# A change to a kernel

A Trainium2 kernel in Tile. Each change is traced through the code before it is run; then its result is given, and at the end why.

## The inputs

From the reference program:

~~~python
kernel_name = 'mk_xattn_seq_d1_seqx_r2_d3dc25'
_drawn_inputs = setup_inputs
def setup_inputs(seed: int=0):
    np.random.seed(seed)
    _w = jnp.asarray
    def _rec_inputs():
        import jax
        import jax.numpy as jnp
        _rk = jax.random.key(seed)
        x = -0.0003929 + 0.9999 * jax.random.normal(jax.random.fold_in(_rk, 1), (8, 512, 1024), jnp.float32)
        _lenS = 512 - jax.random.randint(jax.random.fold_in(_rk, 7), (8,), 0, max(1, 512 // 4) + 1, jnp.int32)
        _lenS2 = 512 - jax.random.randint(jax.random.fold_in(_rk, 8), (8,), 0, max(1, 512 // 4) + 1, jnp.int32)
        _ctx_2048P = jax.random.normal(jax.random.fold_in(_rk, 11), (8, 16, 1024), jnp.float32)
        _ctx_2048c = jax.random.dirichlet(jax.random.fold_in(_rk, 511), 0.3 * jnp.ones((16,), jnp.float32), (8, 512))
        _ctx_2048t = jnp.einsum('bsk,bkd->bsd', _ctx_2048c, _ctx_2048P)
        _ctx_2048t = _ctx_2048t * jax.lax.rsqrt(jnp.mean(jnp.square(_ctx_2048t)) + 1e-12) * 0.953939
        ctx_2048 = 2.81802e-05 + 1.00001 * (_ctx_2048t + 0.3 * jax.random.normal(jax.random.fold_in(_rk, 611), (8, 512, 1024), jnp.float32))
        return (x, ctx_2048)
    x, ctx_2048 = _rec_inputs()
    def _L0_xattn_setup():
        import jax, jax.numpy as jnp
        import numpy as np
        B, C1, C2, N = (8, 512, 512, 1024)
        D = C2 // 8
        key = jax.random.key(seed)
        ks = jax.random.split(key, 8)
        s1 = 1.0 / np.sqrt(C1)
        s2 = 1.0 / np.sqrt(C2)
        return {'x1': jax.random.normal(ks[0], (B, C1, N), jnp.float32), 'x2': jax.random.normal(ks[1], (B, C2, N), jnp.float32), 'Wq': jax.random.uniform(ks[2], (D, C1), jnp.float32, -s1, s1), 'bq': jax.random.uniform(ks[3], (D,), jnp.float32, -s1, s1), 'Wk': jax.random.uniform(ks[4], (D, C2), jnp.float32, -s2, s2), 'bk': jax.random.uniform(ks[5], (D,), jnp.float32, -s2, s2), 'Wv': jax.random.uniform(ks[6], (C1, C2), jnp.float32, -s2, s2), 'bv': jax.random.uniform(ks[7], (C1,), jnp.float32, -s2, s2)}
    _L0_xattn_all = _L0_xattn_setup()
    _L0_xattn_in = {k: v for k, v in _L0_xattn_all.items() if k in ('Wq', 'bq', 'Wk', 'bk', 'Wv', 'bv')}
    del _L0_xattn_all
    return {'x': x, 'ctx_2048': ctx_2048, 'L0_xattn_Wq': _L0_xattn_in['Wq'], 'L0_xattn_bq': _L0_xattn_in['bq'], 'L0_xattn_Wk': _L0_xattn_in['Wk'], 'L0_xattn_bk': _L0_xattn_in['bk'], 'L0_xattn_Wv': _L0_xattn_in['Wv'], 'L0_xattn_bv': _L0_xattn_in['bv']}
def setup_inputs(seed=0):
    import zlib
    import numpy as np
    out = dict(_drawn_inputs(seed))
    spreads = {}
    factors = {'L0_xattn_bq': 2.746, 'L0_xattn_bk': 8.0}
    for name, (base, spread) in spreads.items():
        noise = np.random.default_rng([zlib.crc32(name.encode()), seed]).standard_normal(out[name].shape)
        drawn = base * np.exp(spread * noise) if base else spread * noise
        out[name] = jnp.asarray(drawn.astype(out[name].dtype))
    for name, factor in factors.items():
        out[name] = (out[name] * factor).astype(out[name].dtype)
    return out
~~~

## The kernel

This version passes the check below.

~~~python
from contextlib import ExitStack
import concourse.bass as bass
import concourse.tile as tile
from concourse import mybir
from concourse.bass import ts
from concourse.bass_isa import ReduceOp
from concourse._compat import with_exitstack
F32 = mybir.dt.float32
AF = mybir.ActivationFunctionType
ALU = mybir.AluOpType
@with_exitstack
def kernel_body(
    ctx: ExitStack,
    tc: tile.TileContext,
    x1: bass.AP,
    x2: bass.AP,
    x2T: bass.AP,
    wqk: bass.AP,
    bqk: bass.AP,
    wvT: bass.AP,
    bv: bass.AP,
    out: bass.AP,
):
    nc = tc.nc
    P = 128
    B, C, N = x1.shape
    D = wqk.shape[3]
    CT = C // P
    H = 512
    MH = N // P // 2
    WARM = 12
    lo, hi = slice(0, D), slice(D, 2 * D)
    const = ctx.enter_context(tc.tile_pool(name="const", bufs=1))
    sb = ctx.enter_context(tc.tile_pool(name="sb", bufs=1))
    dram = ctx.enter_context(
        tc.tile_pool(name="dram", bufs=2, space=bass.MemoryType.DRAM)
    )
    ps_s = ctx.enter_context(
        tc.tile_pool(name="ps_s", bufs=2, space=bass.MemoryType.PSUM)
    )
    ps_a = ctx.enter_context(
        tc.tile_pool(name="ps_a", bufs=1, space=bass.MemoryType.PSUM)
    )
    wqk_sb = const.tile([P, 2, CT, D], F32, name="wqk_sb")
    bqk_sb = const.tile([P, 2], F32, name="bqk_sb")
    wq_sb, wk_sb = wqk_sb[:, 0], wqk_sb[:, 1]
    bq_sb, bk_sb = bqk_sb[:, 0:1], bqk_sb[:, 1:2]
    bv_sb = const.tile([P, CT], F32, name="bv_sb")
    w = {
        k: const.tile([P, 2, C // 2], F32, name=f"w_{k}")
        for k in ("11", "12", "21", "22", "S1", "S2", "S4")
    }
    def load_values():
        for r in range(2):
            for k in range(2):
                nc.sync.dma_start(w[f"{r + 1}{k + 1}"], wvT[r, k])
    def left_sums(a, *ks):
        for k in ks:
            if k == "S3":
                nc.vector.tensor_tensor(a["21"], a["11"], a["21"], ALU.subtract)
                a["S3"] = a["21"]
            elif k == "S4":
                nc.vector.tensor_tensor(a[k], a["12"], a["S2"], ALU.subtract)
            else:
                x, y = {"S1": ("21", "22"), "S2": ("11", "S1")}[k]
                nc.vector.tensor_tensor(a[k], a[x], a[y], ALU.subtract)
    def value_sums(*ks):
        for k in ks:
            out, x, y, op = {
                "S1": ("S1", "21", "22", ALU.add),
                "S2": ("S2", "S1", "11", ALU.subtract),
                "S3": ("21", "11", "21", ALU.subtract),
                "S4": ("S4", "12", "S2", ALU.subtract),
            }[k]
            nc.vector.tensor_tensor(w[out], w[x], w[y], op)
        w["S3"] = w["21"]
    class Batch:
        def __init__(self, b):
            self.b = b
            self.a, self.e, self.t, self.y, self.o = {}, {}, {}, {}, {}
            self.mx, self.top, self.den, self.few, self.rden, self.row = {}, {}, {}, {}, {}, {}
            self.tmp, self.bank = {}, {}
            self.inner = {}
    def load_x(s, x):
        s.x = sb.tile([P, CT, N], F32, tag="x", name=f"x_{s.b}_{x.tensor.name}")
        for c in range(CT):
            nc.sync.dma_start(s.x[:, c, :], x[s.b, ts(c, P), :])
    def load_a(s, *ks):
        for k in ks:
            s.a[k] = sb.tile(
                [P, MH, C // 2], F32, tag=f"a{k}", name=f"a{k}_{s.b}", bufs=1 + (k[0] == "2")
            )
            nc.sync.dma_start(s.a[k], x2T[s.b, int(k[0]) - 1, int(k[1]) - 1])
    def sum_a(s, *ks):
        for k in ks:
            if k != "S3":
                s.a[k] = sb.tile([P, MH, C // 2], F32, tag=f"a{k}", name=f"a{k}_{s.b}")
        left_sums(s.a, *ks)
    def begin_s1(s):
        s.a["S1"] = sb.tile([P, MH, C // 2], F32, tag="aS1", name=f"aS1_{s.b}")
        nc.scalar.mul(s.a["S1"], s.a["22"], -1.0)
    def end_s1(s):
        nc.gpsimd.dma_start(s.a["S1"], x2T[s.b, 1, 0], accum_op=ALU.add)
    def negate(s, k):
        if k == "S2":
            s.a[k] = sb.tile([P, MH, C // 2], F32, tag="aS2", name=f"aS2_{s.b}")
        else:
            s.a[k] = s.a["21"]
        nc.scalar.mul(s.a[k], s.a["S1" if k == "S2" else "21"], -1.0)
    def add_11(s, k):
        nc.gpsimd.dma_start(s.a[k], x2T[s.b, 0, 0], accum_op=ALU.add)
    def project(s, nm, w_sb, bank=None):
        if bank:
            ps = ps_a.tile([P, H], F32, tag=bank, name=f"ps_{nm}_{s.b}")
        else:
            ps = ps_s.tile([P, 2, H], F32, tag="sc", name=f"ps_{nm}_{s.b}")[:, 0, :]
        for c in range(CT):
            for h, r in ((0, lo), (1, hi)):
                nc.tensor.matmul(
                    ps[r, :],
                    w_sb[:, c, :],
                    s.x[:, c, ts(h, H)],
                    start=(c == 0),
                    stop=(c == CT - 1),
                )
        return ps
    def queries(s, bank=None):
        ps = project(s, "q", wq_sb, bank)
        s.q = sb.tile([P, N], F32, tag="q", name=f"q_{s.b}", bufs=2)
        def evict():
            halves = ((0, lo, hi), (1, hi, lo))
            for h, r, o in halves:
                nc.scalar.activation(
                    s.q[r, ts(h, H)], ps[r, :], AF.Identity, bias=bq_sb[r, :]
                )
            for h, r, o in halves:
                nc.sync.dma_start(s.q[o, ts(h, H)], s.q[r, ts(h, H)])
        return evict
    def keys(s, bank=None):
        ps = project(s, "k", wk_sb, bank)
        s.k = sb.tile([P, H], F32, tag="k", name=f"k_{s.b}", bufs=2)
        nc.scalar.activation(s.k, ps, AF.Identity, bias=bk_sb)
    def scores(s, h, i, bank=None):
        if i == 0:
            s.e[h] = sb.tile([P, 2, MH, H], F32, tag=f"e{h}", name=f"e_{s.b}_{h}")
        e = s.e[h]
        if bank:
            whole = None
            ps = [
                ps_a.tile([P, H], F32, tag=f"{bank}{g}", name=f"ps_s{bank}{g}_{s.b}_{h}_{i}")
                for g in range(2)
            ]
        else:
            whole = ps_s.tile([P, 2, H], F32, tag="sc", name=f"ps_s_{s.b}_{h}_{i}")
            ps = [whole[:, g, :] for g in range(2)]
        for g, r in ((0, lo), (1, hi)):
            nc.tensor.matmul(
                ps[g], s.k[r, ts(i, P)], s.q[r, ts(h, H)], start=True, stop=True
            )
        def copy(*halves):
            if bank:
                for g in halves or range(2):
                    nc.scalar.copy(e[:, g, i, :], ps[g])
            else:
                nc.scalar.copy(e[:, :, i, :], whole)
        copy.ps = ps
        return copy
    def fold(s, h, i, kind, op):
        e = s.e[h]
        if i == 1:
            s.mx[h] = sb.tile([P, 2, H], F32, tag="fold", name=f"{kind}_{s.b}_{h}", bufs=2)
        f = s.mx[h]
        nc.vector.tensor_tensor(f, e[:, :, 0, :] if i == 1 else f, e[:, :, i, :], op)
    def folds(s, h, kind, op):
        for i in range(1, MH):
            fold(s, h, i, kind, op)
            yield
    def fold_halves(s, h, op):
        f = s.mx[h]
        nc.vector.tensor_tensor(f[:, 0, :], f[:, 0, :], f[:, 1, :], op)
    def highest(s, h, halves=True):
        if halves:
            fold_halves(s, h, ALU.max)
        s.top[h] = sb.tile([P, H], F32, tag="top", name=f"top_{s.b}_{h}", bufs=2)
        nc.gpsimd.partition_all_reduce(s.top[h], s.mx[h][:, 0, :], P, ReduceOp.max)
    def total(s, h):
        fold_halves(s, h, ALU.add)
        spread_total(s, h)
    def total_1(s):
        t = s.t["T3"]
        s.mx[1] = sb.tile([P, 2, H], F32, tag="fold", name=f"sum_{s.b}_1", bufs=2)
        nc.vector.tensor_tensor(s.mx[1], t[:, 0:2, :], t[:, 2:4, :], ALU.add)
        total(s, 1)
    def spread_total(s, h):
        s.den[h] = sb.tile([P, H], F32, tag="den", name=f"den_{s.b}_{h}", bufs=2)
        nc.gpsimd.partition_all_reduce(s.den[h], s.mx[h][:, 0, :], P, ReduceOp.add)
        s.few[h] = sb.tile([P, H // P], F32, tag="few", name=f"few_{s.b}_{h}", bufs=2)
        nc.gpsimd.dma_start(
            s.few[h], s.den[h][0:1, :].rearrange("o (p f) -> o p f", p=P)
        )
    def invert(s, h):
        nc.vector.reciprocal(s.few[h], s.few[h])
        s.row[h] = row = dram.tile([1, H], F32, tag="row", name=f"row_{s.b}_{h}")
        nc.gpsimd.dma_start(row.rearrange("o (p f) -> (o p) f", p=P), s.few[h])
    def spread(s, h):
        s.rden[h] = s.den[h]
        nc.gpsimd.dma_start(s.rden[h], s.row[h].broadcast_to([P, H]))
    def shares(s, h):
        invert(s, h)
        spread(s, h)
    def first_exponentials(s, g, i):
        e = s.e[0][:, g, i, :]
        nc.vector.tensor_tensor(e, e, s.top[0], ALU.subtract)
        nc.scalar.activation(e, e, AF.Exp)
    def lower(s, h, i):
        e = s.e[h][:, :, i, :]
        top = s.top[h].unsqueeze(1).to_broadcast([P, 2, H])
        nc.vector.tensor_tensor(e, e, top, ALU.subtract)
    def lowers(s, h, of, to):
        for i in range(of, to):
            lower(s, h, i)
            yield
    def exponential(s, h, i):
        e = s.e[h][:, :, i, :]
        nc.scalar.activation(e, e, AF.Exp)
    def exponentials(s, h, i):
        lower(s, h, i)
        exponential(s, h, i)
    def right_sums(t, k):
        x, y = {"T1": ("12", "11"), "T2": ("T1", "22"), "T3": ("22", "12")}[k]
        nc.vector.tensor_tensor(t[k], t[x], t[y], ALU.subtract if k == "T1" else ALU.add)
    def open_t(s):
        for n in ("T1", "T2"):
            s.t[n] = sb.tile([P, MH, H], F32, tag=f"e{n}", name=f"e{n}_{s.b}")
        e0, e1 = s.e[0], s.e[1]
        s.t |= {"11": e0[:, 0], "12": e1[:, 0], "21": e0[:, 1], "22": e1[:, 1]}
        s.t["T3"] = s.t["12"]
    def copy_t4(s):
        s.t["T4"] = t4 = sb.tile([P, MH, H], F32, tag="eT4", name=f"eT4_{s.b}")
        for i in (0, 2):
            nc.scalar.mul(t4[:, i : i + 2, :], s.t["21"][:, i : i + 2, :], -1.0)
    def add_t4(s):
        t4 = s.t["T4"]
        for i in (0, 2):
            nc.gpsimd.dma_start(t4[:, i : i + 2, :], s.t["T2"][:, i : i + 2, :], accum_op=ALU.add)
    def sum_t3(s, i):
        t3 = s.t["T3"][:, i : i + 2, :]
        nc.gpsimd.dma_start(t3, s.t["22"][:, i : i + 2, :], accum_op=ALU.add)
    def copy_u1(s, j):
        if j == 0:
            s.tmp[1] = sb.tile([P, 2, H], F32, tag="yT1", name=f"uy1_{s.b}")
        nc.scalar.copy(s.tmp[1][:, j, :], s.bank["a", j])
    def sum_e(s, *ks):
        order = [(k, i) for i in (0, 2) for k in ks]
        for k, i in order if s.b == 0 else sorted(order):
            right_sums({n: v[:, i : i + 2, :] for n, v in s.t.items()}, k)
    def half_sums(s, i, *ks):
        for k in ks:
            right_sums({n: v[:, i : i + 2, :] for n, v in s.t.items()}, k)
    def parts_6(s, k0):
        if k0 == 0:
            for j in range(2):
                s.bank["a", j] = s.bank["a", j]
        for j in range(2):
            ps = s.bank["a", j]
            for k in (k0, k0 + 1):
                nc.tensor.matmul(
                    ps, s.a["S2"][:, k, ts(j, P)], s.t["T2"][:, k, :], start=False, stop=False, skip_group_check=True
                )
            if k0:
                if j == 0:
                    s.tmp[6] = sb.tile([P, 2, H], F32, tag="u6", name=f"uy6_{s.b}")
                nc.scalar.copy(s.tmp[6][:, j, :], ps)
    def keys_parts(s):
        ps = ps_s.tile([P, 2, H], F32, tag="sc", name=f"ps_k_{s.b}")[:, 0, :]
        s.k = sb.tile([P, H], F32, tag="k", name=f"k_{s.b}", bufs=2)
        def add(*tiles):
            for c in tiles:
                for h, r in ((0, lo), (1, hi)):
                    nc.tensor.matmul(
                        ps[r, :], wk_sb[:, c, :], s.x[:, c, ts(h, H)], start=(c == 0), stop=(c == CT - 1)
                    )
            if c == CT - 1:
                nc.scalar.activation(s.k, ps, AF.Identity, bias=bk_sb)
        return add
    def sum_y(s, k):
        y = s.y
        if k == "T2":
            for n in ("T1", "T2", "T4"):
                y[n] = sb.tile([P, 2, H], F32, tag=f"y{n}", name=f"y{n}_{s.b}")
            nc.vector.tensor_tensor(y["T2"], y["11"], y["T3"], ALU.add)
        else:
            nc.vector.tensor_tensor(y[k], y["22" if k == "T1" else "21"], y["T2"], ALU.subtract)
    def iter_t4(s):
        sum_y(s, "T4")
        yield
    HALVES = left, right = slice(0, H // 2), slice(H // 2, H)
    MULT = {
        1: ("11", "11", "a", True),
        2: ("12", "21", "c", True),
        6: ("S2", "T2", "a", False),
        7: ("S3", "T3", "c", True),
        5: ("S1", "T1", "a", False),
        3: ("S4", "22", "a", False),
        4: ("22", "T4", "c", False),
    }
    def o_bank(s, bank):
        return {"a": "c", "c": "a"}.get(bank, bank) if s.b == B - 1 else bank
    def multiply(s, stage, i, left, right, n_k, last=False, hook=None, rows=range(2)):
        ka, kb, bank, opens = MULT[i]
        if stage == "o":
            bank = o_bank(s, bank)
            if i == 2:
                bank, opens = "p", False
        for j in rows:
            if opens:
                s.bank[bank, j] = ps_a.tile(
                    [P, H], F32, tag=f"{bank}{j}", name=f"ps_{stage}{bank}{j}_{s.b}_{i}"
                )
            ps = s.bank[bank, j]
            for n in HALVES if last and j else (slice(0, H),):
                for k in range(n_k):
                    nc.tensor.matmul(
                        ps[:, n],
                        left[ka][:, k, ts(j, P)],
                        right[kb][:, k, n],
                        start=opens and k == 0,
                        stop=i in (2, 3, 4) and k == n_k - 1,
                        skip_group_check=True,
                    )
            if i in (1, 6, 5):
                if j == 0:
                    s.tmp[i] = sb.tile([P, 2, H], F32, tag=f"u{i}", name=f"u{stage}{i}_{s.b}")
                nc.scalar.copy(s.tmp[i][:, j, :], ps)
                if hook and j == 0:
                    hook()
    def multiply_o1(s):
        for j in range(2):
            s.bank["p", j] = ps = ps_s.tile([P, 2, H], F32, tag="sc", name=f"ps_o1{j}_{s.b}")[:, 0, :]
            for k in range(2):
                nc.tensor.matmul(
                    ps, w["11"][:, k, ts(j, P)], s.y["11"][:, k, :], start=k == 0, stop=False, skip_group_check=True
                )
            bank = o_bank(s, "a")
            s.bank[bank, j] = a = ps_a.tile([P, H], F32, tag=f"{bank}{j}", name=f"ps_o{bank}{j}_{s.b}_1")
            nc.scalar.copy(a, ps)
    LEFT = (
        ("S3", "11", "21", ALU.subtract),
        ("S1", "21", "22", ALU.add),
        ("S2", "11", "S1", ALU.subtract),
        ("S4", "12", "S2", ALU.add),
    )
    def weave(*streams):
        streams = list(streams)
        while streams:
            for stream in list(streams):
                if next(stream, "end") == "end":
                    streams.remove(stream)
    def left_stream(s, i, x, tag):
        v = {f"{p + 1}{q + 1}": x[:, ts(q, MH // 2), ts(p, P)] for p in range(2) for q in range(2)}
        sums = sb.tile([P, 4, MH // 2, P], F32, tag=tag, name=f"aI{i}_{s.b}")
        s.inner[i] = v
        for z, (k, x, y, op) in enumerate(LEFT):
            v[k] = sums[:, z]
            nc.vector.tensor_tensor(v[k], v[x], v[y], op)
            yield
    def inner_left(s, i, x, tag):
        weave(left_stream(s, i, x, tag))
    def right_stream(s, i, x, *tags):
        half = x.shape[1] // 2
        v = {f"{q + 1}{r + 1}": x[:, ts(q, half), ts(r, H // 2)] for q in range(2) for r in range(2)}
        last = 4 // len(tags)
        shape = [P, last, half, H // 2]
        sums = [sb.tile(shape, F32, tag=t, name=f"eI{i}{t}_{s.b}") for t in tags]
        both, t2, t4 = sums[0][:, 0:2], sums[-1][:, last - 2], sums[-1][:, last - 1]
        part = x.rearrange("p (q k) (r n) -> p q k r n", q=2, r=2)
        nc.vector.tensor_tensor(
            both, part[:, :, :, 1, :], part[:, 0].rearrange("p k r n -> p r k n"), ALU.subtract
        )
        s.inner[i, "t"] = v | {"T1": both[:, 0], "T3": both[:, 1], "T2": t2, "T4": t4}
        yield
        nc.vector.tensor_tensor(t2, both[:, 0], v["22"], ALU.subtract)
        yield
        nc.vector.tensor_tensor(t4, v["21"], t2, ALU.add)
        yield
    def inner_right(s, i, x, *tags):
        weave(right_stream(s, i, x, *tags))
    def inner_product(s, i, z, ps, opens, *copies):
        ka, kb, _, _ = MULT[z]
        n_k = s.inner[i][ka].shape[1]
        for k in range(n_k):
            nc.tensor.matmul(
                ps,
                s.inner[i][ka][:, k, :],
                s.inner[i, "t"][kb][:, k, :],
                start=opens and k == 0,
                stop=z in (2, 3, 4) and k == n_k - 1,
                skip_group_check=True,
            )
        for copy in copies:
            nc.scalar.copy(copy, ps)
    def inner_parts(s, i):
        ks = ("third", "chain") if i in (2, 7) else ("chain", "third")
        of = {k: ps_s.tile([P, 2, H], F32, tag="sc", name=f"ps_i{i}{k}_{s.b}")[:, 0, left] for k in ks}
        return of["chain"], of["third"]
    def left_values(k):
        x = w[k]
        v = {f"{p + 1}{q + 1}": x[:, q : q + 1, ts(p, P)] for p in range(2) for q in range(2)}
        sums = const.tile([P, 4, 1, P], F32, name=f"w_I{k}")
        for z, (k, x, y, op) in enumerate(LEFT):
            v[k] = sums[:, z]
            nc.vector.tensor_tensor(v[k], v[x], v[y], op)
        return v
    def multiply_57(s):
        s.inner["o7"] = inner_w["o7"]
        on, fresh = o_bank(s, "a"), o_bank(s, "c")
        bank = [ps_a.tile([P, H], F32, tag=f"{fresh}{j}", name=f"ps_o{fresh}{j}_{s.b}_7") for j in range(2)]
        s.bank[fresh, 0], s.bank[fresh, 1] = b0, b1 = bank
        chain, third = inner_parts(s, "o7")
        v = sb.tile([P, 2, H], F32, tag="aI3", name=f"vo7_{s.b}")[:, 0, left]
        s.tmp[5] = sb.tile([P, 2, H], F32, tag="u5", name=f"uo5_{s.b}")
        def plain(i, j, *ks, parts=(slice(0, H),)):
            ps, (ka, kb) = s.bank[on, j], (("S1", "T1"), ("S4", "22"))[i == 3]
            for n in parts:
                for k in ks:
                    nc.tensor.matmul(
                        ps[:, n],
                        w[ka][:, k, ts(j, P)],
                        s.y[kb][:, k, n],
                        start=False,
                        stop=i == 3 and k == 1,
                        skip_group_check=True,
                    )
            if i == 5 and 1 in ks:
                nc.scalar.copy(s.tmp[5][:, j, :], ps)
        plain(5, 0, 0, 1)
        inner_product(s, "o7", 1, chain, True, b0[:, left])
        inner_product(s, "o7", 7, third, True, v)
        plain(5, 1, 0)
        inner_product(s, "o7", 6, chain, False, b1[:, left])
        inner_product(s, "o7", 2, b0[:, left], False)
        plain(5, 1, 1)
        inner_product(s, "o7", 5, chain, False, b0[:, right])
        inner_product(s, "o7", 4, b1[:, left], False)
        nc.scalar.copy(b1[:, right], chain)
        plain(3, 0, 0)
        inner_product(s, "o7", 3, b0[:, right], False)
        plain(3, 0, 1)
        if s.b < B - 1:
            plain(3, 1, 0, 1)
        def rest():
            plain(3, 1, 0, 1, parts=HALVES)
        def complete():
            b = b1.rearrange("p (a n) -> p a n", a=2)
            nc.vector.tensor_tensor(b, b, v.unsqueeze(1).to_broadcast([P, 2, H // 2]), ALU.add)
        return complete, rest
    def multiply_seeded(s, i, v_tag, hooks={}, bank=None):
        bank = bank or MULT[i][2]
        def fresh(j):
            s.bank[bank, j] = ps = ps_a.tile(
                [P, H], F32, tag=f"{bank}{j}", name=f"ps_y{bank}{j}_{s.b}_{i}"
            )
            return ps
        b0 = fresh(0)
        chain, third = inner_parts(s, i)
        v = sb.tile([P, 2, H], F32, tag=v_tag, name=f"v{i}_{s.b}")[:, 0, left]
        def step(z, ps, opens, out=None, of=None):
            inner_product(s, i, z, ps, opens)
            if out is not None:
                nc.scalar.copy(out, of)
            if z in hooks:
                hooks[z]()
        step(1, chain, True, b0[:, left], chain)
        step(7, third, True, v, third)
        b1 = fresh(1)
        step(6, chain, False, b1[:, left], chain)
        step(2, b0[:, left], False)
        step(5, chain, False, b0[:, right], chain)
        step(4, b1[:, left], False, b1[:, right], chain)
        step(3, b0[:, right], False)
        def complete():
            b = b1.rearrange("p (a n) -> p a n", a=2)
            nc.vector.tensor_tensor(b, b, v.unsqueeze(1).to_broadcast([P, 2, H // 2]), ALU.add)
        return complete
    def join_67(s):
        nc.vector.tensor_tensor(s.tmp[6], s.tmp[6], s.tmp[7], ALU.add)
    def copy_7(s, j):
        if j == 0:
            s.tmp[7] = sb.tile([P, 2, H], F32, tag="u1", name=f"uy7_{s.b}")
        nc.scalar.mul(s.tmp[7][:, j, :], s.bank["c", j], -1.0)
    def evict_t3(s):
        s.y["T3"] = y = sb.tile([P, 2, H], F32, tag="y12", name=f"yT3_{s.b}")
        for j in range(2):
            nc.vector.tensor_tensor(
                y[:, j, :], s.tmp[7][:, j, :], s.bank["c", j], ALU.subtract
            )
    def scale_y(s, *ks):
        for k in ks:
            rden = s.rden[k in ("T3", "22")].unsqueeze(1).to_broadcast([P, 2, H])
            nc.vector.tensor_tensor(s.y[k], s.y[k], rden, ALU.mult)
    RESULT = {"11": ("c", 1), "22": ("c", 5), "12": ("a", None), "21": ("c", 6)}
    def evict_y(s, k):
        bank, add = RESULT[k]
        if k == "22" or s.b == B - 1 and k == "21":
            bank, add = "a", 6
        s.y[k] = y = sb.tile([P, 2, H], F32, tag=f"y{k}", name=f"y{k}_{s.b}")
        for j in range(2):
            if k == "21":
                nc.vector.tensor_tensor(y[:, j, :], s.tmp[add][:, j, :], s.bank[bank, j], ALU.subtract)
            else:
                nc.vector.tensor_tensor(y[:, j, :], s.bank[bank, j], s.tmp[add][:, j, :], ALU.add)
    def block(s, k, x):
        r, h = int(k[0]) - 1, int(k[1]) - 1
        return x[s.b, 2 * r * P : 2 * (r + 1) * P, ts(h, H)].rearrange("(t p) n -> p t n", p=P)
    def add_x1(s, k):
        nc.gpsimd.dma_start(s.tmp[RESULT[k][1]], block(s, k, x1), accum_op=ALU.add)
    def evict_o(s, k):
        bank, add = RESULT[k] if k != "11" else ("p", None)
        bank = o_bank(s, bank)
        r, h = int(k[0]) - 1, int(k[1]) - 1
        def bias(j):
            return bv_sb[:, 2 * r + j : 2 * r + j + 1]
        if s.b == B - 1 and k == "11":
            o = s.x[:, 0:2, ts(h, H)]
            for j in range(2):
                nc.vector.scalar_tensor_tensor(
                    o[:, j, :], s.bank[bank, j], bias(j), o[:, j, :], ALU.add, ALU.add
                )
                nc.sync.dma_start(out[s.b, ts(j, P), ts(h, H)], o[:, j, :])
            return
        if s.b == B - 1 and add is None:
            for j, n, engine in (
                (0, slice(0, H), nc.sync), (1, left, nc.scalar), (1, right, nc.sync)
            ):
                o = s.x[:, 2 * r + j, ts(h, H)][:, n]
                nc.vector.scalar_tensor_tensor(
                    o, s.bank[bank, j][:, n], bias(j), o, ALU.add, ALU.add
                )
                engine.dma_start(out[s.b, ts(2 * r + j, P), ts(h, H)][:, n], o)
            return
        if s.b == B - 1:
            o = s.x[:, 2 * r : 2 * r + 2, ts(h, H)]
            for j in range(2):
                nc.vector.scalar_tensor_tensor(
                    o[:, j, :], s.bank[bank, j], bias(j), o[:, j, :], ALU.add, ALU.add
                )
            for j in range(2):
                nc.vector.tensor_tensor(o[:, j, :], o[:, j, :], s.tmp[add][:, j, :], ALU.add)
                nc.sync.dma_start(out[s.b, ts(2 * r + j, P), ts(h, H)], o[:, j, :])
            return
        if add is None:
            o = sb.tile([P, 2, H], F32, tag="u1" if k == "11" else "r", name=f"r{k}_{s.b}")
            for j in range(2):
                nc.scalar.activation(o[:, j, :], s.bank[bank, j], AF.Identity, bias=bias(j))
        else:
            u = s.tmp[add]
            o = sb.tile([P, 2, H], F32, tag="y12", name=f"o{k}_{s.b}") if k == "21" else u
            for j in range(2):
                nc.vector.scalar_tensor_tensor(
                    o[:, j, :], s.bank[bank, j], bias(j), u[:, j, :], ALU.add, ALU.add
                )
        if k != "21":
            nc.gpsimd.dma_start(o, block(s, k, x1), accum_op=ALU.add)
        nc.sync.dma_start(block(s, k, out), o)
    def add_tile(s, h, i):
        nc.gpsimd.dma_start(s.mx[h], s.e[h][:, :, i, :], accum_op=ALU.add)
    def copy_first(s, h):
        s.mx[h] = sb.tile([P, 2, H], F32, tag="fold", name=f"sum_{s.b}_{h}", bufs=2)
        nc.scalar.copy(s.mx[h], s.e[h][:, :, 0, :])
    def sums(s, h):
        for i in range(1, MH):
            fold(s, h, i, "sum", ALU.add)
        total(s, h)
    def head_queries(s, x_sb, h, bank=None):
        if bank:
            ps = ps_a.tile([P, H], F32, tag=bank, name=f"ps_q_{s.b}_{h}")
        else:
            ps = ps_s.tile([P, 2, H], F32, tag="sc", name=f"ps_q_{s.b}_{h}")[:, 0, :]
        def add(*tiles):
            for c in tiles:
                for r in (lo, hi):
                    nc.tensor.matmul(
                        ps[r, :], wq_sb[:, c, :], x_sb[:, c, ts(h, H)], start=(c == 0), stop=(c == CT - 1)
                    )
            if c == CT - 1:
                nc.scalar.activation(s.q[:, ts(h, H)], ps, AF.Identity, bias=bq_sb)
        return add
    def head_keys(s, n, bank):
        ps = ps_a.tile([P, H], F32, tag=bank, name=f"ps_k{bank}_{s.b}")
        def add(*tiles):
            for c in tiles:
                for h, r in ((0, lo), (1, hi)):
                    nc.tensor.matmul(
                        ps[r, n], wk_sb[:, c, :], s.x[:, c, ts(h, H)][:, n], start=(c == 0), stop=(c == CT - 1)
                    )
            if c == CT - 1:
                nc.scalar.activation(s.k[:, n], ps[:, n], AF.Identity, bias=bk_sb)
        return add
    def head(s):
        s.q = sb.tile([P, N], F32, tag="q", name=f"q_{s.b}", bufs=2)
        s.k = sb.tile([P, H], F32, tag="k", name=f"k_{s.b}", bufs=2)
        x1_sb = sb.tile([P, CT, N], F32, tag="x", name="x1_head")
        x2_sb = sb.tile([P, 2, MH, H], F32, tag="e1", name="x2_head")
        s.x = x2_sb.rearrange("p a (b t) n -> p (a b) (t n)", t=2)
        def load_x1(c, h):
            nc.sync.dma_start(
                x1_sb[:, c : c + 2, ts(h, H)],
                x1[s.b, c * P : (c + 2) * P, ts(h, H)].rearrange("(t p) n -> p t n", p=P),
            )
        nc.gpsimd.dma_start(bqk_sb, bqk)
        nc.gpsimd.dma_start(bv_sb, bv)
        nc.scalar.dma_start(wqk_sb, wqk)
        warm = const.tile([P, P], F32, name="warm")
        nc.vector.memset(warm, 0.0)
        ps = ps_a.tile([P, H], F32, tag="a0", name="ps_warm")
        for _ in range(WARM):
            nc.tensor.matmul(ps[:, 0:P], warm, warm, start=True, stop=True)
        load_x1(0, 0)
        load_x1(2, 0)
        for n in HALVES:
            for c in range(CT):
                to, of = (
                    x.rearrange("p (h n) -> p h n", h=2)[:, :, n]
                    for x in (s.x[:, c, :], x2[s.b, ts(c, P), :])
                )
                nc.sync.dma_start(to, of)
        nc.scalar.activation(warm[:, 0:1], warm[:, 0:1], AF.Exp)
        load_x1(0, 1)
        load_x1(2, 1)
        load_a(s, "21", "22", "11", "12")
        load_values()
        tiles = range(CT)
        head_queries(s, x1_sb, 0, "c1")(*tiles)
        head_keys(s, left, "c0")(*tiles)
        more_keys = head_keys(s, right, "a0")
        more_keys(0)
        s.mx[0] = f = sb.tile([P, 2, H], F32, tag="fold", name=f"max_{s.b}_0", bufs=2)
        copies = [scores(s, 0, i) for i in range(2)]
        for g in range(2):
            nc.scalar.copy(s.e[0][:, g, 0, :], copies[0].ps[g])
            nc.vector.tensor_tensor(f[:, g, :], s.e[0][:, g, 0, :], copies[1].ps[g], ALU.max)
        fold_halves(s, 0, ALU.max)
        more_keys(*tiles[1:])
        copies[1]()
        more_queries = head_queries(s, x1_sb, 1)
        more_queries(0)
        for i, bank in ((2, "a"), (3, "c")):
            copy = scores(s, 0, i, bank)
            for g in range(2):
                nc.vector.tensor_tensor(f[:, 0, :], f[:, 0, :], copy.ps[g], ALU.max)
            copy()
        highest(s, 0, halves=False)
        sum_a(s, "S1", "S2")
        more_queries(*tiles[1:])
        load_x(states[1], x1)
        copies = [scores(s, 1, 0), scores(s, 1, 1), scores(s, 1, 2, "c")]
        for g in range(2):
            for i in range(MH):
                first_exponentials(s, g, i)
        for copy in copies:
            copy()
        fold(s, 0, 1, "sum", ALU.add)
        fold(s, 0, 2, "sum", ALU.add)
        fold(s, 1, 1, "max", ALU.max)
    def head_second(s, n):
        scores(s, 1, 3)()
        fold(s, 1, 2, "max", ALU.max)
        value_sums("S1", "S2")
        fold(s, 1, 3, "max", ALU.max)
        queries(n)()
        load_x(n, x2)
        highest(s, 1)
        weave(left_stream(s, 5, s.a["S1"], "i2"))
        for i in range(MH - 1):
            exponentials(s, 1, i)
    def scores_and(n, h, i_bank, bank, project):
        for i in range(MH):
            scores(n, h, i, bank if i == i_bank else None)()
        return project()
    def nothing():
        pass
    def period(s, n, nn, nnn):
        late = s.b >= 1
        five = late and nn is not None
        def first(i, rows=range(2)):
            multiply(s, "y", i, s.a, s.t, MH, rows=rows)
        def second(i):
            if i == 1:
                multiply_o1(s)
            else:
                multiply(s, "o", i, w, s.y, 2, n is None and i == 3)
        def next_queries():
            evict = queries(nn, "c0")
            load_x(nn, x2)
            if five:
                return evict
            evict()
        def next_keys():
            keys(nn)
            if nnn:
                load_x(nnn, x1)
        def scores_0():
            then = scores_and(n, 0, 1 if nn else 2, "c", next_queries if nn else nothing)
            if nn is None:
                first(6, (1,))
            if s.b:
                for i in range(1, MH):
                    fold(n, 0, i, "max", ALU.max)
                highest(n, 0)
            return then
        def add_exponential(i):
            exponential(n, 0, i)
            add_tile(n, 0, i)
        def first_sum():
            copy_first(n, 0)
            add_tile(n, 0, 1)
        open_t(s)
        if s.b == 0:
            multiply(s, "y", 1, s.a, s.t, MH, hook=lambda: negate(s, "S3"))
            add_11(s, "S3")
            head_second(s, n)
            half_sums(s, 0, "T1", "T2")
            exponentials(s, 1, MH - 1)
            fold(s, 0, 3, "sum", ALU.add)
            s.a["S4"] = sb.tile([P, MH, C // 2], F32, tag="aS4", name=f"aS4_{s.b}")
            nc.scalar.mul(s.a["S4"], s.a["S2"], -1.0)
            nc.gpsimd.dma_start(s.a["S4"], x2T[s.b, 0, 1], accum_op=ALU.add)
            copy_t4(s)
            half_sums(s, 2, "T1", "T2")
            sum_t3(s, 0)
            sum_t3(s, 2)
            load_a(n, "11")
            first(2)
            total(s, 0)
            evict_y(s, "11")
            more_keys = keys_parts(n)
            more_keys(0, 1)
            parts_6(s, 0)
            more_keys(2, 3)
            load_x(nn, x1)
            parts_6(s, 2)
            total_1(s)
            weave(right_stream(s, 5, s.t["T1"], "y21", "u5"))
            add_t4(s)
            load_a(n, "21", "22")
            scores_0()
            shares(s, 0)
            weave(left_stream(s, 7, s.a["S3"], "yT4"), right_stream(s, 7, s.t["T3"], "yT1", "yT2"))
            complete_5 = multiply_seeded(s, 5, "r")
            weave(left_stream(s, 3, s.a["S4"], "aI3"), right_stream(s, 3, s.t["22"], "eT1"))
            complete_5()
            complete_7 = multiply_seeded(s, 7, "y12")
            fold(n, 0, 1, "max", ALU.max)
            fold(n, 0, 2, "max", ALU.max)
            complete_7()
            copy_7(s, 0)
            fold(n, 0, 3, "max", ALU.max)
            highest(n, 0)
            shares(s, 1)
            complete_3 = multiply_seeded(s, 3, "r", {7: lambda: copy_7(s, 1)}, "c")
            join_67(s)
            evict_y(s, "22")
            lower(n, 0, 0)
            lower(n, 0, 1)
            complete_3()
            evict_t3(s)
            weave(left_stream(s, 4, s.a["22"], "a12"), right_stream(s, 4, s.t["T4"], "eT2"))
            scale_y(s, "11", "T3", "22")
        else:
            complete_1 = multiply_seeded(s, 1, "y11")
            sum_e(s, "T1", "T2")
            complete_1()
            sums_5 = left_stream(s, 5, s.a["S1"], "i2"), right_stream(s, 5, s.t["T1"], "y21", "u1")
            sum_t3(s, 0)
            sum_t3(s, 2)
            if n:
                weave(left_stream(s, 7, s.a["S3"], "yT4"))
                total_1(s)
                invert(s, 0)
            else:
                weave(left_stream(s, 7, s.a["S3"], "yT4"))
                weave(*sums_5)
            complete_2 = multiply_seeded(
                s, 2, "y22", {5: lambda: copy_u1(s, 0), 4: lambda: copy_u1(s, 1)}
            )
            if n is None:
                total_1(s)
            complete_2()
            evict_y(s, "11")
            copy_t4(s)
            add_t4(s)
            first(6, (0,) if n and nn is None else range(2))
            if n:
                weave(*sums_5)
            if n:
                sum_a(s, "S4")
                evict_q = scores_0()
                spread(s, 0)
                shares(s, 1)
            if n:
                weave(right_stream(s, 7, s.t["T3"], "yT1", "yT2"), left_stream(s, 3, s.a["S4"], "aI3"))
            else:
                sum_a(s, "S4")
                weave(right_stream(s, 7, s.t["T3"], "yT1", "yT2"), left_stream(s, 3, s.a["S4"], "aI3"))
                invert(s, 0)
                spread(s, 0)
            complete_5 = multiply_seeded(
                s, 5, "r", {6: evict_q} if five else {}, "a"
            )
            complete_5()
            if n is None:
                shares(s, 1)
            if n:
                weave(right_stream(s, 3, s.t["22"], "eT1"), lowers(n, 0, 0, 1))
            else:
                inner_right(s, 3, s.t["22"], "eT1")
            complete_7 = multiply_seeded(s, 7, "y12")
            complete_7()
            hooks = {7: lambda: copy_7(s, 1)}
            if n:
                hooks |= {6: lambda: exponential(n, 0, 0), 4: lambda: exponential(n, 0, 1)}
            copy_7(s, 0)
            if n:
                lower(n, 0, 1)
            complete_3 = multiply_seeded(s, 3, "r", hooks, "c")
            if n is None:
                inner_left(s, 4, s.a["22"], "a12")
            join_67(s)
            evict_y(s, "22")
            if n is None:
                inner_right(s, 4, s.t["T4"], "eT2")
            if n:
                for i in range(2, MH):
                    lower(n, 0, i)
            complete_3()
            evict_t3(s)
        if n:
            if s.b:
                load_a(n, "11")
            begin_s1(n)
            if nn is None:
                load_x(n, x1)
            if nn:
                scores_and(n, 1, 2, "a", nothing)
            else:
                scores(n, 1, 0)()
                scores(n, 1, 1)()
                third = scores(n, 1, 2, "a")
                third(0)
                scores(n, 1, 3)()
                third(1)
            if s.b == 0:
                exponential(n, 0, 0)
            elif nn:
                first_sum()
            end_s1(n)
            if nn:
                next_keys()
        if late and n:
            weave(left_stream(s, 4, s.a["22"], "a12"), right_stream(s, 4, s.t["T4"], "eT2"))
        if late:
            scale_y(s, "11", "T3", "22")
        sum_y(s, "T2")
        if s.b == 0:
            sum_y(s, "T1")
        if five:
            weave(folds(n, 1, "max", ALU.max))
        hooks = {}
        if s.b == 0:
            hooks = {6: lambda: exponential(n, 0, 1), 4: lambda: copy_first(n, 0)}
        elif n:
            hooks = {6: lambda: add_exponential(2), 5: lambda: exponential(n, 0, 3)}
            if nn is None:
                hooks[7] = first_sum
        complete_4 = multiply_seeded(s, 4, "r", hooks, "c" if n else "a")
        if five:
            highest(n, 1)
        complete_4()
        if late and n:
            negate(n, "S3")
        if n:
            load_a(n, "12")
        if nn:
            load_a(nn, "21", "22")
        evict_y(s, "21")
        if n is None:
            sum_y(s, "T1")
        if five:
            add_tile(n, 0, 3)
            add_11(n, "S3")
        scale_y(s, "21")
        if s.b == 0:
            add_tile(n, 0, 1)
            sum_y(s, "T4")
        if late and n:
            sum_y(s, "T1")
        if five:
            weave(iter_t4(s), right_stream(s, "o7", s.y["T3"], "eT1"))
        elif s.b:
            sum_y(s, "T4")
        if n is None:
            inner_right(s, "o7", s.y["T3"], "eT1")
        if late and n and not five:
            weave(folds(n, 1, "max", ALU.max), right_stream(s, "o7", s.y["T3"], "eT1"))
            highest(n, 1)
            add_11(n, "S3")
        second(1)
        if s.b == 0:
            exponentials(n, 0, 2)
            exponentials(n, 0, 3)
            add_tile(n, 0, 2)
            weave(folds(n, 1, "max", ALU.max))
            highest(n, 1)
            value_sums("S3", "S4")
            inner_w["o7"] = left_values("21")
        second(6)
        if n:
            add_x1(s, "21")
        if s.b == 0:
            negate(n, "S3")
            add_11(n, "S3")
        if s.b == 0:
            lower(n, 1, 0)
            lower(n, 1, 1)
        second(2)
        evict_o(s, "11")
        if n:
            if not five:
                add_tile(n, 0, 3)
            if late:
                inner_left(n, 1, n.a["11"], "i2")
        if late:
            complete_7, rest = multiply_57(s)
        else:
            second(5)
        if s.b == 0:
            exponential(n, 1, 0)
            exponential(n, 1, 1)
        if n:
            for i in range(MH) if s.b else (2,):
                exponentials(n, 1, i)
        if late:
            complete_7()
        else:
            second(7)
        if n:
            negate(n, "S2")
            add_11(n, "S2")
        evict_o(s, "22")
        if s.b == 0:
            exponentials(n, 1, 3)
            inner_left(n, 1, n.a["11"], "i2")
        if n:
            weave(
                right_stream(n, 1, n.e[0][:, 0], "yT1", "yT2"), left_stream(n, 2, n.a["12"], "aS4")
            )
            inner_right(n, 2, n.e[0][:, 1], "eT4")
            if s.b == 0:
                second(3)
            evict_o(s, "12")
            second(4)
            total(n, 0)
            evict_o(s, "21")
        else:
            second(4)
            evict_o(s, "21")
            rest()
            evict_o(s, "12")
    inner_w = {}
    states = [Batch(b) for b in range(B)] + [None, None, None]
    with tc.manual_schedule():
        head(states[0])
        for b in range(B):
            period(*states[b : b + 4])
_OUT = (8, 512, 1024)
def kernel(x, ctx_2048, L0_xattn_Wq, L0_xattn_bq, L0_xattn_Wk, L0_xattn_bk, L0_xattn_Wv, L0_xattn_bv):
    import numpy as _np
    import concourse.bacc as _bacc
    import concourse.tile as _tile
    from concourse.bass_utils import run_bass_kernel_spmd as _run
    laid = {
        "x1": _np.asarray(x),
        "x2": _np.asarray(ctx_2048),
        "x2T": _np.asarray(ctx_2048).reshape(8, 2, 256, 2, 4, 128).transpose(0, 1, 3, 5, 4, 2),
        "wqk": _np.stack([_np.asarray(L0_xattn_Wq), _np.asarray(L0_xattn_Wk)]).reshape(2, 64, 4, 128).transpose(3, 0, 2, 1),
        "bqk": _np.stack([_np.asarray(L0_xattn_bq), _np.asarray(L0_xattn_bk)] * 2).reshape(2, 2, 64).transpose(0, 2, 1).reshape(128, 2),
        "wvT": _np.asarray(L0_xattn_Wv).reshape(2, 256, 2, 2, 128).transpose(0, 2, 4, 3, 1),
        "bv": _np.asarray(L0_xattn_bv).reshape(-1, 128).T,
    }
    nc = _bacc.Bacc("TRN2", target_bir_lowering=False, num_devices=1)
    arrays, args = {}, []
    for name, a in laid.items():
        a = _np.ascontiguousarray(a)
        arrays[f"in_{name}_dram"] = a
        args.append(nc.dram_tensor(f"in_{name}_dram", a.shape, mybir.dt.from_np(a.dtype), kind="ExternalInput").ap())
    args.append(nc.dram_tensor("out_0_dram", _OUT, F32, kind="ExternalOutput").ap())
    with _tile.TileContext(nc) as tc:
        kernel_body(tc, *args)
    r = _run(nc, [arrays], core_ids=[0])
    return r.results[0]["out_0_dram"]
~~~

## The check

Each version is built for the chip and then run in the instruction-level simulator with its race detector on. The run must end, and the outputs must be finite and agree with the reference within bounds. A version can fail by a data race, a semaphore race, a deadlock, NaN or inf, wrong values, a read of memory that it has not written, or a refusal by the build. The simulator fills memory that was never written with NaN and refuses most reads of bytes that still belong to an earlier tile. Tile gives a tile its slot at its first write; tiles of one tag take their slots in the order in which the code first writes them, while other ready work may be reordered; a deadlock over slots is found when the kernel is built.

## Change 1, to the kernel above

~~~diff
--- before.py
+++ after.py
@@ -81,6 +81,7 @@
             self.mx, self.top, self.den, self.few, self.rden, self.row = {}, {}, {}, {}, {}, {}
             self.tmp, self.bank = {}, {}
             self.inner = {}
+            self.six = 1 <= b < B - 2
     def load_x(s, x):
         s.x = sb.tile([P, CT, N], F32, tag="x", name=f"x_{s.b}_{x.tensor.name}")
         for c in range(CT):
@@ -246,9 +247,13 @@
     def sum_t3(s, i):
         t3 = s.t["T3"][:, i : i + 2, :]
         nc.gpsimd.dma_start(t3, s.t["22"][:, i : i + 2, :], accum_op=ALU.add)
+    def copy_u6(s, j):
+        if j == 0:
+            s.tmp[6] = sb.tile([P, 2, H], F32, tag="u6", name=f"uy6_{s.b}")
+        nc.scalar.copy(s.tmp[6][:, j, :], s.bank["a", j])
     def copy_u1(s, j):
         if j == 0:
-            s.tmp[1] = sb.tile([P, 2, H], F32, tag="yT1", name=f"uy1_{s.b}")
+            s.tmp[1] = sb.tile([P, 2, H], F32, tag="y22" if s.six else "yT1", name=f"uy1_{s.b}")
         nc.scalar.copy(s.tmp[1][:, j, :], s.bank["a", j])
     def sum_e(s, *ks):
         order = [(k, i) for i in (0, 2) for k in ks]
@@ -400,7 +405,7 @@
         for copy in copies:
             nc.scalar.copy(copy, ps)
     def inner_parts(s, i):
-        ks = ("third", "chain") if i in (2, 7) else ("chain", "third")
+        ks = ("third", "chain") if i in ((1, 6, 7) if s.six else (2, 7)) else ("chain", "third")
         of = {k: ps_s.tile([P, 2, H], F32, tag="sc", name=f"ps_i{i}{k}_{s.b}")[:, 0, left] for k in ks}
         return of["chain"], of["third"]
     def left_values(k):
@@ -463,7 +468,10 @@
             return ps
         b0 = fresh(0)
         chain, third = inner_parts(s, i)
-        v = sb.tile([P, 2, H], F32, tag=v_tag, name=f"v{i}_{s.b}")[:, 0, left]
+        if v_tag == "top" or s.b == B - 1 and v_tag == "r":
+            v = sb.tile([P, H], F32, tag="top", name=f"v{i}_{s.b}", bufs=2)[:, left]
+        else:
+            v = sb.tile([P, 2, H], F32, tag=v_tag, name=f"v{i}_{s.b}")[:, 0, left]
         def step(z, ps, opens, out=None, of=None):
             inner_product(s, i, z, ps, opens)
             if out is not None:
@@ -478,7 +486,7 @@
         step(5, chain, False, b0[:, right], chain)
         step(4, b1[:, left], False, b1[:, right], chain)
         step(3, b0[:, right], False)
-        def complete():
+        def complete(b1=b1):
             b = b1.rearrange("p (a n) -> p a n", a=2)
             nc.vector.tensor_tensor(b, b, v.unsqueeze(1).to_broadcast([P, 2, H // 2]), ALU.add)
         return complete
@@ -559,9 +567,13 @@
                 nc.vector.scalar_tensor_tensor(
                     o[:, j, :], s.bank[bank, j], bias(j), u[:, j, :], ALU.add, ALU.add
                 )
-        if k != "21":
-            nc.gpsimd.dma_start(o, block(s, k, x1), accum_op=ALU.add)
-        nc.sync.dma_start(block(s, k, out), o)
+        def leave():
+            if k != "21":
+                nc.gpsimd.dma_start(o, block(s, k, x1), accum_op=ALU.add)
+            nc.sync.dma_start(block(s, k, out), o)
+        if k == "12":
+            return leave
+        leave()
     def add_tile(s, h, i):
         nc.gpsimd.dma_start(s.mx[h], s.e[h][:, :, i, :], accum_op=ALU.add)
     def copy_first(s, h):
@@ -727,8 +739,6 @@
             nc.gpsimd.dma_start(s.a["S4"], x2T[s.b, 0, 1], accum_op=ALU.add)
             copy_t4(s)
             half_sums(s, 2, "T1", "T2")
-            sum_t3(s, 0)
-            sum_t3(s, 2)
             load_a(n, "11")
             first(2)
             total(s, 0)
@@ -739,6 +749,7 @@
             more_keys(2, 3)
             load_x(nn, x1)
             parts_6(s, 2)
+            sum_e(s, "T3")
             total_1(s)
             weave(right_stream(s, 5, s.t["T1"], "y21", "u5"))
             add_t4(s)
@@ -770,46 +781,59 @@
             complete_1 = multiply_seeded(s, 1, "y11")
             sum_e(s, "T1", "T2")
             complete_1()
-            sums_5 = left_stream(s, 5, s.a["S1"], "i2"), right_stream(s, 5, s.t["T1"], "y21", "u1")
+            sums_5 = (
+                left_stream(s, 5, s.a["S1"], "i2"),
+                right_stream(s, 5, s.t["T1"], "u5" if s.six else "y21", "u1"),
+            )
             sum_t3(s, 0)
             sum_t3(s, 2)
+            s.leave()
+            if n:
+                invert(s, 0)
+            if s.six:
+                weave(left_stream(s, 6, s.a["S2"], "aI3"), right_stream(s, 6, s.t["T2"], "yT2", "y21"))
+            else:
+                weave(*sums_5)
+            if n is None:
+                weave(left_stream(s, 7, s.a["S3"], "yT4"))
+            complete_2 = multiply_seeded(
+                s, 2, "yT1" if s.six else "y22", {5: lambda: copy_u1(s, 0), 4: lambda: copy_u1(s, 1)}
+            )
+            complete_2()
+            evict_y(s, "11")
+            if s.six:
+                weave(*sums_5)
+                complete_6 = multiply_seeded(s, 6, "top")
+                copy_u6(s, 0)
+                copy_u6(s, 1)
+                nc.gpsimd.dma_start(s.tmp[6], s.tmp[1], accum_op=ALU.add)
+            else:
+                copy_t4(s)
+                add_t4(s)
+                first(6, (0,) if n and nn is None else range(2))
             if n:
                 weave(left_stream(s, 7, s.a["S3"], "yT4"))
+            sum_a(s, "S4")
+            if n:
                 total_1(s)
-                invert(s, 0)
-            else:
-                weave(left_stream(s, 7, s.a["S3"], "yT4"))
-                weave(*sums_5)
-            complete_2 = multiply_seeded(
-                s, 2, "y22", {5: lambda: copy_u1(s, 0), 4: lambda: copy_u1(s, 1)}
-            )
-            if n is None:
-                total_1(s)
-            complete_2()
-            evict_y(s, "11")
-            copy_t4(s)
-            add_t4(s)
-            first(6, (0,) if n and nn is None else range(2))
-            if n:
-                weave(*sums_5)
-            if n:
-                sum_a(s, "S4")
                 evict_q = scores_0()
+                if s.six:
+                    copy_t4(s)
+                    add_t4(s)
+                    complete_6(s.tmp[6][:, 1, :])
                 spread(s, 0)
                 shares(s, 1)
             if n:
                 weave(right_stream(s, 7, s.t["T3"], "yT1", "yT2"), left_stream(s, 3, s.a["S4"], "aI3"))
             else:
-                sum_a(s, "S4")
                 weave(right_stream(s, 7, s.t["T3"], "yT1", "yT2"), left_stream(s, 3, s.a["S4"], "aI3"))
+                total_1(s)
                 invert(s, 0)
                 spread(s, 0)
             complete_5 = multiply_seeded(
                 s, 5, "r", {6: evict_q} if five else {}, "a"
             )
             complete_5()
-            if n is None:
-                shares(s, 1)
             if n:
                 weave(right_stream(s, 3, s.t["22"], "eT1"), lowers(n, 0, 0, 1))
             else:
@@ -825,6 +849,7 @@
             complete_3 = multiply_seeded(s, 3, "r", hooks, "c")
             if n is None:
                 inner_left(s, 4, s.a["22"], "a12")
+                shares(s, 1)
             join_67(s)
             evict_y(s, "22")
             if n is None:
@@ -957,7 +982,7 @@
             inner_right(n, 2, n.e[0][:, 1], "eT4")
             if s.b == 0:
                 second(3)
-            evict_o(s, "12")
+            n.leave = evict_o(s, "12")
             second(4)
             total(n, 0)
             evict_o(s, "21")
~~~

### Trace

**Step 1. The diff in order.**
- `Batch.six = 1 <= b < B - 2`: true for b = 1..5 with B = 8.
- `copy_u6`: ScalarE copies banks `a0`/`a1` into a new `u6` tile.
- `copy_u1`: tag `y22` instead of `yT1` when six.
- `inner_parts`: order of the two `sc` tiles changes to `(1, 6, 7)` when six.
- `multiply_seeded`: `v` may come from tag `top`; `complete` takes a `b1` argument.
- `evict_o`: for `"12"` the two DMAs become a returned `leave`.
- Batch 0: two `sum_t3` DMAs go and `sum_e(s, "T3")` on VectorE replaces them.
- Late periods: product 6 becomes a seeded inner product for six, with operands in `aI3`, `yT2`, `y21`; `sums_5` takes `u5`, `u1`; `sum_a(s, "S4")`, `total_1`, `invert`, `copy_t4`, `add_t4` and `shares(s, 1)` move.
- Period tail: `n.leave = evict_o(s, "12")`.

**Step 2. Batch 0.** Does T3 still exist before its first reader? `sum_e(s, "T3")` computes `22 + 12` into `s.t["12"]` after `first(2)` and before `total_1(s)`, which reads `s.t["T3"]`. Neither `parts_6` nor the half sums of T1 and T2 read T3. `12` is no longer needed by T1, since both `half_sums` calls stand earlier. The values agree with the removed accumulating DMAs.

**Step 3. `leave`.** Who sets `s.leave` before b = 1 calls it? Period 0 has n, so it runs `n.leave = evict_o(s, "12")`. Inside `evict_o`, batches 0..6 reach the last part; batch 7 returns earlier by `s.b == B - 1 and add is None`, and its call keeps no result. The closure holds the earlier batch's `o` in tag `r`. The next writer of `r` is `multiply_seeded(s, 5, "r", ...)`, which comes after `s.leave()`; product 1's `v` is in `y11` and product 2's in `yT1` or `y22`. That order frees `r` in time.

**Step 4. New tag users in a six period, b = 1.**
- `yT2` and `y21` for the right sums of 6: `yT2` last held the inner right sums of product 1, whose matmuls are emitted. `y21` held batch 0's `y["21"]`, last read by `second(2)` and `sum_y(s, "T4")`. Size is [128, 2, 2, 256], 1024 words a partition, equal to [P, 2, H].
- `aI3`: previous holder is an earlier left sum or `vo7`, both finished; the next, left 3, comes after product 6.
- `yT1` for `v2`: product 1 has read it; right 7 follows `complete_2`.
- `y22` for `tmp[1]`: batch 0's `y["22"]` was last read by `second(3)`; `evict_y(s, "22")` follows the DMA that adds `tmp[1]` into `tmp[6]`.
- `u5`, `u1`: previous results left by DMA in the prior period; `copy_7` takes `u1` only after product 5.
None of these has a reader emitted after its successor's first write.

**Step 5. `top`.** `v6` takes one of two slots. `highest(n, 0)` inside `scores_0` takes the other, freed by the `lower(s, 1, ...)` work of the prior period. `highest(n, 1)` needs `v6`'s slot, but `complete_6` stands before it. No cycle there.

**Step 6. Arithmetic of product 6.** Does U6 still equal P1 + P6? `copy_u6` copies rows 0 and 1 before the third term is added; the DMA adds `tmp[1]`, which is P1; `complete_6(s.tmp[6][:, 1, :])` adds `v` to both halves of row 1, as `complete` did on the bank. The DMA and the VectorE add touch the same tile, so Tile orders them. `join_67` then reads the sum. As values, this holds.

**Step 7. Moved `copy_t4`.** In the old text the order was `copy_t4(s)`, `add_t4(s)`, `first(6, ...)`, ..., `scores_0()`. For six it is now:

`evict_q = scores_0()`
`if s.six: copy_t4(s); add_t4(s); complete_6(...)`

What does `copy_t4` read? `nc.scalar.mul(t4[:, i : i + 2, :], s.t["21"][:, i : i + 2, :], -1.0)`. `open_t` sets `"21": e0[:, 1]` with `e0 = s.e[0]`. That is a view of the tile of tag `e0`, not a copy.

What does `scores_0` write? `scores(n, 0, 0)` runs `s.e[h] = sb.tile([P, 2, MH, H], F32, tag=f"e{h}", ...)` for batch n, so tag `e0` again. Pool `sb` has `bufs=1` and this call passes no `bufs`: one slot. The first write is `nc.scalar.copy(e[:, :, 0, :], whole)`.

At b = 1: `e0` belongs to batch 1. `scores(2, 0, 0)` must place batch 2's tile in that slot, and it can have it only once all accesses of batch 1's tile are done. Those include the two `scalar.mul` of `copy_t4(1)`, emitted later.

**Step 8. Can the later read run first?** Both are ScalarE instructions inside `tc.manual_schedule()`. `copy(2, 0, 0)` waits for the slot's release; the release waits for `copy_t4(1)`; `copy_t4(1)` is behind the waiting copy in ScalarE's order. The Trainium skill's PSUM page states that ScalarE's queue is strict FIFO, so `copy_t4` cannot pass. Even a reordering would need the build to lift it past all of `scores_0`, which `tc.manual_schedule()` does not allow.

Could `s.t["21"]` have been rebound? `open_t` binds it once for s, and nothing between rebinds it; `s.t["T3"] = s.t["12"]` concerns `e1`. Could a different tile be used by the next batch? No, `tag=f"e{h}"` with h = 0 is fixed. The circle stands.

**Step 9. Remaining places.** For b = 6 and 7, `copy_t4` keeps its place before `scores_0` or has no following scores. In b = 7, `shares(s, 1)` comes before `scale_y` reads `rden[1]`, and `total_1` before `invert(s, 0)` leaves `few[1]` written first. `sum_a(s, "S4")` follows product 2's reads of `aS4`. Nothing earlier than b = 1's `scores_0` fails.

**Step 10. Forecast.** The one certain fault is the single `e0` slot: the next batch's first score copy waits on a read emitted behind it on the same engine. It should be met while the kernel is built, as a slot deadlock, ahead of any stale read or wrong value, because no instruction gets the slot.

Verdict before the run: it deadlocks (chance of passing: 4 in 100).

### Result

The version deadlocked.

~~~text
DeadlockException: Deadlock detected!
Tile x_3_in_x2_dram_914 (needed by I-915, InstDMACopy from kernel.py::88) is waiting for a slot of tag 'x' of pool 'sb' (bufs=1); all of that tag's slots are held by x_3_in_x1_dram_588.
Tile e_2_0_885 (needed by I-889, InstTensorCopy from kernel.py::166) is waiting for a slot of tag 'e0' of pool 'sb' (bufs=1); all of that tag's slots are held by e_1_0_383.
Tile ps_s_2_0_3_900 (needed by I-901, InstMatmult from kernel.py::158) is waiting for a slot of tag 'sc' of pool 'ps_s' (bufs=2); all of that tag's slots are held by ps_s_2_0_0_886, ps_s_2_0_2_896.
If the tiles on a line above must be live at the same time, raise bufs= for their tag or give some of them another tag.
  line 1022, in kernel: with _tile.TileContext(nc) as tc:
~~~

## Trying a fix

Step 7 found it: `e_2_0_885` waits at I-889 for tag `e0` (bufs=1), held by `e_1_0_383`, which `copy_t4` still has to read. The lines for `x_3_in_x2_dram_914` and `ps_s_2_0_3_900` follow from the blocked copy. Moving only that read ahead of `scores_0` suffices.

~~~diff
--- before.py
+++ after.py
@@ -817,7 +817,8 @@
             if n:
                 total_1(s)
+                if s.six:
+                    copy_t4(s)
                 evict_q = scores_0()
                 if s.six:
-                    copy_t4(s)
                     add_t4(s)
                     complete_6(s.tmp[6][:, 1, :])
~~~

`copy_t4` becomes the last reader of the old `e0` tile and precedes its successor's first write. Its own tag `eT4` is free, since product 2 has read the inner sums there. `add_t4` reads only `eT2` and `eT4`, so it can stay behind the scores with `complete_6`. No tile or byte is added. The remaining risk is a second slot circle that the first one hid, in the new uses of `top`, `u5` or `y22`; the recount of their readers finds none. Chance of passing: 87 in 100.

The patched version passed the check.

The pass confirms that moving `copy_t4(s)` ahead of `scores_0()` cures the fault, and that no second slot circle was hidden behind it; the patched version was not run on a chip. The inner form of product 6 and the later `add_t4` stay. Given up is the part of the change that put the negated copy behind the next batch's scores.

## Why change 1 failed

The rule is that a one-slot tag passes on only after the last access of its old tile, so under `tc.manual_schedule()` no such access may stand behind the first write of the next tile, either in the order of its own engine or through a chain of waits over other engines. It comes from Tile's slot allocation, and the deadlock message confirms it. Before the change, late periods ran `copy_t4(s)` before `scores_0()`, so the last read of the old `e0` tile came first.

On a chip. The build stops while the instructions are being ordered, so no program exists and nothing reaches a chip.

The trace in hindsight. Steps 7 and 8 decided it, and they hold: the first followed `s.t["21"]` to a view of `e0`, the second closed the circle on ScalarE. Step 8 took hardware FIFO as its support; the decisive order is that of the code under `tc.manual_schedule()`, which the step did name. The failing build stopped before the arithmetic of step 6 and the tags of steps 4, 5 and 9 could be tested as a whole. The patched version ran them, and its outputs agree with the reference within bounds.

To carry over. When an instruction is moved past code that allocates the next batch's tile under a one-slot tag, resolve the aliases it reads: if it reads or writes the old tile of that tag and stands behind the new tile's first write under a fixed schedule, on the same engine or through a chain of waits over other engines, the slot never frees.
